# A change to a kernel

A Trainium2 kernel in raw Bass. Each change is traced through the code before it is run; then its result is given, and at the end why.

## The inputs

From the reference program:

~~~python
kernel_name = 'mk_seq_preln_d1_jaxref_r8_9956cf'
_drawn_inputs = setup_inputs
def setup_inputs(seed: int=0):
    np.random.seed(seed)
    _w = jnp.asarray
    def _L0_attn_setup():
        import jax, jax.numpy as jnp
        import numpy as np
        NUM_HEADS = 16
        EPS = 1e-06
        def _split_heads(t, h):
            b, s, d = t.shape
            return t.reshape(b, s, h, d // h).transpose(0, 2, 1, 3)
        key = jax.random.key(seed)
        ks = jax.random.split(key, 6)
        b, s, d = (4, 512, 128)
        scale = 1.0 / np.sqrt(d)
        return {'x': jax.random.normal(ks[0], (b, s, d), dtype=jnp.float32), 'wq': jax.random.normal(ks[1], (d, d), dtype=jnp.float32) * scale, 'wk': jax.random.normal(ks[2], (d, d), dtype=jnp.float32) * scale, 'wv': jax.random.normal(ks[3], (d, d), dtype=jnp.float32) * scale, 'wo': jax.random.normal(ks[4], (d, d), dtype=jnp.float32) * scale, 'bo': jnp.zeros((d,), dtype=jnp.float32)}
    _L0_attn_in = _L0_attn_setup()
    def _L0_ffn_setup():
        import jax, jax.numpy as jnp
        import numpy as np
        D_MODEL = 128
        N_EXPERTS = 16
        TOP_K = 2
        EXPERT_DIM = 128
        SHARED_DIM = 256
        B, T = (2, 128)
        key = jax.random.key(seed)
        ks = jax.random.split(key, 7)
        std = 0.02
        return {'x': jax.random.normal(ks[0], (B, T, D_MODEL), dtype=jnp.float32), 'router_w': jax.random.normal(ks[1], (N_EXPERTS, D_MODEL), dtype=jnp.float32) * std, 'gate_up_w': jax.random.normal(ks[2], (N_EXPERTS, D_MODEL, 2 * EXPERT_DIM), dtype=jnp.float32) * std, 'down_w': jax.random.normal(ks[3], (N_EXPERTS, EXPERT_DIM, D_MODEL), dtype=jnp.float32) * std, 'shared_gate_w': jax.random.normal(ks[4], (SHARED_DIM, D_MODEL), dtype=jnp.float32) * std, 'shared_up_w': jax.random.normal(ks[5], (SHARED_DIM, D_MODEL), dtype=jnp.float32) * std, 'shared_down_w': jax.random.normal(ks[6], (D_MODEL, SHARED_DIM), dtype=jnp.float32) * std}
    _L0_ffn_in = _L0_ffn_setup()
    _d = {'L0_attn_x': _L0_attn_in['x'], 'L0_attn_wq': _L0_attn_in['wq'], 'L0_attn_wk': _L0_attn_in['wk'], 'L0_attn_wv': _L0_attn_in['wv'], 'L0_attn_wo': _L0_attn_in['wo'], 'L0_attn_bo': _L0_attn_in['bo'], 'L0_ffn_router_w': _L0_ffn_in['router_w'], 'L0_ffn_gate_up_w': _L0_ffn_in['gate_up_w'], 'L0_ffn_down_w': _L0_ffn_in['down_w'], 'L0_ffn_shared_gate_w': _L0_ffn_in['shared_gate_w'], 'L0_ffn_shared_up_w': _L0_ffn_in['shared_up_w'], 'L0_ffn_shared_down_w': _L0_ffn_in['shared_down_w']}
    _x0 = _d['L0_attn_x']
    _d['L0_attn_x'] = jax.random.normal(jax.random.fold_in(jax.random.key(seed), 1), (16, 256, 128), dtype=_x0.dtype)
    del _x0
    return _d
def setup_inputs(seed=0):
    import zlib
    import numpy as np
    out = dict(_drawn_inputs(seed))
    spreads = {'L0_attn_bo': (0.0, 0.1)}
    factors = {'L0_attn_wq': 3.425,
     'L0_ffn_router_w': 8.0,
     'L0_ffn_gate_up_w': 8.0,
     'L0_ffn_down_w': 8.0,
     'L0_ffn_shared_gate_w': 6.899,
     'L0_ffn_shared_up_w': 6.837,
     'L0_ffn_shared_down_w': 6.81}
    for name, (base, spread) in spreads.items():
        noise = np.random.default_rng([zlib.crc32(name.encode()), seed]).standard_normal(out[name].shape)
        drawn = base * np.exp(spread * noise) if base else spread * noise
        out[name] = jnp.asarray(drawn.astype(out[name].dtype))
    for name, factor in factors.items():
        out[name] = (out[name] * factor).astype(out[name].dtype)
    return out
~~~

## The kernel

This version passes the check below. Parts that the changes do not touch are left out, as marked.

~~~python
import concourse.bass as bass
from concourse import mybir
from contextlib import ExitStack
P = 128
D = 128
HEADS = 16
HD = D // HEADS
BATCHES, SEQ = 16, 256
TOKENS = BATCHES * SEQ
EXPERTS, TOP_K = 16, 2
EXP_DIM = 128
SHARED = 256
LN_EPS, ATT_EPS = 1e-5, 1e-6
QUAD = 4
QTOK = QUAD * P
NQ = TOKENS // QTOK
SPQ = QTOK // SEQ
RK = D + HEADS
REGION = TOKENS + P
REGION_BLOCKS = REGION // P
ROW = D + 2
SKIP = 1 << 20
PAIRS = TOP_K * TOKENS
MAX_BLOCKS = PAIRS // P + EXPERTS - 1
BODY = 16
TURNS = -(-MAX_BLOCKS // BODY)
# ... lines 27 to 34 stand in the diff
C_BASE = C_IOTA + EXPERTS
C_SLOT = C_BASE + EXPERTS
C_CUM = C_SLOT + 1
C_ALL = C_CUM + 2 * EXPERTS
W_Q, W_KV, W_O, W_R = 0, D, 3 * D, 4 * D
W_ALL = 4 * D + EXPERTS
F_GU = 0
F_DN = EXPERTS * 2 * EXP_DIM
F_SG = F_DN + EXPERTS * D
F_SU = F_SG + SHARED
F_SD = F_SU + SHARED
F_ALL = F_SD + SHARED // P * D
def preln_block(nc, x, w_att, bo, w_ffn, consts, tokid, out):
    F32, BF16 = mybir.dt.float32, mybir.dt.bfloat16
    U32, I32 = mybir.dt.uint32, mybir.dt.int32
# ... lines 50 to 52 left out
    with ExitStack() as ctx:
        def sb(name, shape, dt=F32):
            return ctx.enter_context(nc.sbuf_tensor(name, shape, dt))
# ... lines 56 to 61 left out
        res_v = results.rearrange("(k q b p j) c -> k q p b (j c)", k=TOP_K, b=SPQ, p=P, j=2)
        X = sb("X", [P, NQ * QTOK])
        X1 = sb("X1", [P, NQ * QTOK])
        ZT = sb("ZT", [P, NQ * QTOK])
# ... lines 66 to 68 left out
        TOK = sb("TOK", [P, NQ * QUAD * TOP_K], U32)
# ... lines 70 to 76 left out
        a_stat = sb("a_stat", [P, QUAD, 6])
        a_mv = sb("a_mv", [P, QUAD, 2])
        a_rs = sb("a_rs", [P, 6, QUAD])
# ... lines 80 to 87 left out
        V = sb("V", [P, 2, QUAD, D + 4])
# ... lines 89 to 93 left out
        c_stat = sb("c_stat", [P, QUAD, 6])
        c_mv = sb("c_mv", [P, QUAD, 2])
        c_rs = sb("c_rs", [P, 6, QUAD])
        Z = sb("Z", [P, 2, QUAD, TOP_K, ROW])
        zT = sb("zT", [P, QTOK])
        top = sb("top", [P, QUAD, 8])
        top_i = sb("top_i", [P, QUAD, 8], U32)
        onehot = sb("onehot", [P, QUAD, TOP_K, EXPERTS])
# ... lines 102 to 105 left out
        slot_k = sb("slot_k", [P, QUAD, TOP_K, EXPERTS])
        ROWS = sb("ROWS", [P, 2, QUAD, TOP_K], U32)
        gate_e = sb("gate_e", [P, QUAD, TOP_K])
        gate_1 = sb("gate_1", [P, QUAD, TOP_K])
        pad = sb("pad", [P, ROW])
        pad_at = sb("pad_at", [1, EXPERTS], I32)
        nb_a = sb("nb_a", [EXPERTS, P], I32)
        nb_b = sb("nb_b", [EXPERTS, P], I32)
        nb = sb("nb", [EXPERTS, P])
        before = sb("before", [P, EXPERTS])
        before_nb = sb("before_nb", [P, EXPERTS])
        blk = sb("blk", [P, 8])
        table_f = sb("table_f", [P, 2])
        table_b = sb("table_b", [1, LEAD + P], I32)
        table_e = sb("table_e", [1, LEAD + P], I32)
        XS = sb("XS", [P, BODY, ROW])
        Y = sb("Y", [P, BODY, D])
        xT = sb("xT", [P, 2, P])
# ... lines 124 to 131 stand in the diff
        pQ = pb("pQ", [P, 512])
        pKVN = pb("pKVN", [P, QUAD, 256])
        pKV = pb("pKV", [P, 2, 256])
        pN = pb("pN", [P, QUAD, 256])
        pZ = pb("pZ", [P, 512])
        pO = pN[:, 0:2, :].rearrange("p a c -> p (a c)")
        pL = pZ[:, 0:QUAD * EXPERTS].rearrange("p (t e) -> p t e", e=EXPERTS)
        pR = pZ[:, 128:128 + QUAD * EXPERTS].rearrange("p (t e) -> p t e", e=EXPERTS)
        pX = pT[:, 0:P]
        pGU = [pQ, pZ]
        pHT = pKV[:, 0, 0:P]
        pY = pKVN[:, 0, 0:D]
        pSG = pKVN[:, 2:4, :].rearrange("p a c -> p (a c)")
        pSU = pN[:, 0:2, :].rearrange("p a c -> p (a c)")
        pSD = pN[:, 2, :]
        s_cn, s_wa, s_wf = sem("s_cn"), sem("s_wa"), sem("s_wf")
        waited = sem("waited")
        s_x = sem("s_x")
        s_ones, s_tri, s_bo, s_bo_all = sem("s_ones"), sem("s_tri"), sem("s_bo"), sem("s_bo_all")
        s_xb = sem("s_xb")
        a_stats, a_aggr, a_rstd, a_norm = sem("a_stats"), sem("a_aggr"), sem("a_rstd"), sem("a_norm")
        a_ln, a_y, a_n1, a_n2 = sem("a_ln"), sem("a_y"), sem("a_n1"), sem("a_n2")
        a_shift = sem("a_shift")
        c_ln, c_y, c_n1, c_n2 = sem("c_ln"), sem("c_y"), sem("c_n1"), sem("c_n2")
        a_T, a_xT, a_q, a_kv = sem("a_T"), sem("a_xT"), sem("a_q"), sem("a_kv")
        a_rk, a_ek, a_rq, a_eq, a_v = sem("a_rk"), sem("a_ek"), sem("a_rq"), sem("a_eq"), sem("a_v")
        a_kf, a_qf = sem("a_kf"), sem("a_qf")
        b_kv, b_mask1, b_mask, b_num = sem("b_kv"), sem("b_mask1"), sem("b_mask"), sem("b_num")
        b_den, b_rden, b_att = sem("b_den"), sem("b_rden"), sem("b_att")
        b_T, b_aT, b_wo = sem("b_T"), sem("b_aT"), sem("b_wo")
        c_x1, c_stats, c_aggr, c_rstd = sem("c_x1"), sem("c_stats"), sem("c_aggr"), sem("c_rstd")
        c_z, c_zdup, c_T, c_zT, c_zT2 = sem("c_z"), sem("c_zdup"), sem("c_T"), sem("c_zT"), sem("c_zT2")
        c_lg, c_top, c_idx = sem("c_lg"), sem("c_top"), sem("c_idx")
        c_oh, c_ch, c_rank, c_chq, c_cha = sem("c_oh"), sem("c_ch"), sem("c_rank"), sem("c_chq"), sem("c_cha")
        c_slot, c_slotk, c_rows = sem("c_slot"), sem("c_slotk"), sem("c_rows")
        c_ge, c_g1, c_pay = sem("c_ge"), sem("c_g1"), sem("c_pay")
# ... lines 168 to 175 left out
        h_gu, h_silu, h_h, h_d, h_add = sem("h_gu"), sem("h_silu"), sem("h_h"), sem("h_d"), sem("h_add")
        yl = [sem("yl0"), sem("yl1")]
        c_sum, c_out, s_out = sem("c_sum"), sem("c_out"), sem("s_out")
        def wait(eng, semaphore, count):
            if not isinstance(count, int) or count > 0:
                eng.wait_ge(semaphore, count)
        def quad(t, q):
            return t[:, bass.ds(q * QTOK, QTOK)]
        def steps(eng, step):
            for s in range(3):
                step(s, s % 2)
            with eng.Fori(0, 2) as it:
                for u in range(2):
                    step(it * 2 + (3 + u), (3 + u) % 2)
            for s in range(7, NQ + 2):
                step(s, s % 2)
        def wait_apart(eng, semaphore, count):
            eng.wait_ge(semaphore, count)
            eng.sem_inc(waited, 1)
        def has(s, lag):
            return not isinstance(s, int) or 0 <= s - lag < NQ
        def values(eng, row, start, count, most):
            return nc.values_load_multi_w_load_instructions(
                row[0:1, bass.ds(start, count)], engines=(eng.engine,), min_val=0, max_val=most,
                skip_runtime_bounds_check_because="the table is clamped where it is made")[1]
        def pads(eng, half):
            n = EXPERTS // 2
            for at in values(eng, pad_at, half * n, n, EXPERTS * REGION - P):
                eng.dma_start(routed[bass.ds(at, P), :], pad[:, :]).then_inc(t_pads, 16)
        block = ctx.enter_context(nc.Block())
        @block.sync
        def _(sp):
            sp.dma_start(quad(X, 0).rearrange("p (b f) -> p b f", b=SPQ), x_v[0]).then_inc(s_x, 16)
            sp.dma_start(bo_row[0:1, :], bo).then_inc(s_bo, 16)
            sp.wait_ge(s_x, 16)
            with sp.Fori(1, NQ) as q:
                sp.dma_start(quad(X, q).rearrange("p (b f) -> p b f", b=SPQ),
                             x_v[bass.ds(q, 1)].rearrange("o p b f -> (o p) b f")).then_inc(s_x, 16)
                wait_apart(sp, s_x, q * 16 + 16)
# ... lines 215 to 218 left out
            for s_ in scat:
                sp.wait_ge(s_, 16 * QUAD * TOP_K * NQ // 2)
            sp.wait_ge(t_table, 2)
            def load(it):
                at = values(sp, table_b, it * BODY + LEAD, BODY, EXPERTS * REGION_BLOCKS)
                for j in range(BODY):
                    wait(sp, ysc[j], it * 16)
                    sp.dma_start(XS[:, j, :], routed[bass.ds(at[j] * P, P), :]).then_inc(xs[j], 16)
            load(0)
            with sp.Fori(1, TURNS) as it:
                load(it)
            for s_ in ysc:
                sp.wait_ge(s_, 16 * TURNS)
            def load_y(q, par):
                for k in range(TOP_K):
                    sp.dma_start(YL[:, par, k, :].rearrange("p (b f) -> p b f", b=SPQ),
                                 res_v[k, bass.ds(q, 1)].rearrange("o p b f -> (o p) b f")
# ... lines 236 to 238 left out
            with sp.Fori(1, NQ // 2) as it:
                for par in range(2):
                    sp.wait_ge(c_sum, it * 2 + (par - 1))
                    load_y(it * 2 + par, par)
            sp.wait_ge(s_out, 16 * NQ)
        @block.gpsimd
        def _(pool):
            pool.wait_ge(s_bo_all, 2)
            bo_q = bo_all[:, :].unsqueeze(1).to_broadcast([P, QUAD, D])
            with pool.Fori(0, NQ) as q:
                pool.wait_ge(s_x, q * 16 + 16)
                nc.gpsimd.tensor_tensor(quad(X1, q).rearrange("p (t c) -> p t c", t=QUAD),
                                        quad(X, q).rearrange("p (t c) -> p t c", t=QUAD),
                                        bo_q, ALU.add).then_inc(s_xb, 1)
            def dispatch(q, par):
                pool.wait_ge(c_rows, q + 1)
                pool.wait_ge(c_pay, q + 1)
                wait_apart(pool, c_zdup, q + 1)
                for t in range(QUAD):
                    for k in range(TOP_K):
                        nc.gpsimd.indirect_dma_start(
                            routed, bass.IndirectOffsetOnAxis(ap=ROWS[:, par, t, k:k + 1], axis=0),
                            Z[:, par, t, k, :], None).then_inc(scat[par], 16)
            with pool.Fori(0, NQ // 2) as it:
                for par in range(2):
                    dispatch(it * 2 + par, par)
            with pool.Fori(0, TURNS) as it:
                for j in range(BODY):
                    wait_apart(pool, s_y, it * BODY + (j + 1))
                    nc.gpsimd.indirect_dma_start(
                        results, bass.IndirectOffsetOnAxis(ap=XS[:, j, D:D + 1].bitcast(U32), axis=0),
                        Y[:, j, :], None, bounds_check=PAIRS - 1, oob_is_err=False).then_inc(ysc[j], 16)
            with pool.Fori(0, NQ // 2) as it:
                for par in range(2):
                    pool.wait_ge(yl[par], it * 32 + 32)
                    nc.gpsimd.tensor_tensor(ysum[:, par, :], YL[:, par, 0, :], YL[:, par, 1, :],
                                            ALU.add).then_inc(c_sum, 1)
                    pool.wait_ge(c_out, it * 2 + (par + 1))
        @block.scalar
        def _(act):
            act.dma_start(CN[:, :], consts).then_inc(s_cn, 16)
            act.dma_start(WA[:, :], w_att).then_inc(s_wa, 16)
            act.dma_start(TOK[:, :], tokid).then_inc(s_cn, 16)
            act.dma_start(WF[:, :], w_ffn).then_inc(s_wf, 16)
            def rstd(mv, rs, aggr, ln, y, q):
                act.wait_ge(aggr, q + 1)
                nc.scalar.activation(rs[:, 0, :], mv[:, :, 1], ACT.Ln, bias=eps[:, 0:1]).then_inc(ln, 1)
                act.wait_ge(ln, q + 1)
                nc.scalar.activation(rs[:, 1, :], rs[:, 0, :], ACT.Exp, scale=-0.5).then_inc(y, 1)
            act.preload_act_table_set("natural_log_exp_and_others")
            rstd(a_mv, a_rs, a_aggr, a_ln, a_y, 0)
            def norm1(q, par):
                act.wait_ge(a_shift, q + 1)
                wait(act, a_T, q - 1)
                for t in range(QUAD):
                    i = nc.scalar.activation(XN[:, par, t, :], X[:, bass.ds(q * QTOK + t * D, D)], ACT.Identity,
                                             bias=a_rs[:, 5, t:t + 1], scale=a_rs[:, 4, t:t + 1])
# ... lines 296 to 320 stand in the diff
                    nc.scalar.copy(V[:, par, :, 0:D], pKVN[:, :, D:2 * D]).then_inc(a_v, 1)
# ... lines 322 to 346 stand in the diff
                wait(act, s_h, n - 1)
                nc.scalar.activation(sg[:, j % 2, :], pGU[j % 2][:, 0:EXP_DIM], ACT.Silu).then_inc(s_silu, 1)
# ... lines 349 to 370 stand in the diff
                        scaled(n - 3, (j - 3) % BODY)
            body(0, True)
            with act.Fori(1, TURNS) as it:
                body(it, False)
# ... lines 375 to 384 stand in the diff
            nc.vector.memset(ones[:, :], 1.0)
            nc.vector.memset(chosen_all[:, :], 0.0)
            nc.vector.memset(table_e[0:1, 0:LEAD], 0).then_inc(t_table, 1)
            nc.vector.memset(eps[:, :], LN_EPS)
            nc.vector.memset(pad[:, :], 0.0).then_inc(t_pad, 1)
            nc.vector.memset(V[:, :, :, D:D + 1], 1.0).then_inc(s_ones, 1)
            dve.wait_ge(t_pad, 1)
            nc.vector.memset(pad[:, D:D + 1].bitcast(U32), SKIP).then_inc(s_ones, 1)
            dve.wait_ge(s_cn, 32)
# ... lines 394 to 429 stand in the diff
                                                c_mv[:, t, 0:1], c_rs[:, 4, t:t + 1], ALU.subtract, ALU.mult)
                i.then_inc(c_z, 1)
            def mask(q):
                dve.wait_ge(b_kv, q + 1)
                wait(dve, b_num, q)
                nc.vector.tensor_tensor(
                    KV[:, :, 0:D], pKV[:, :, 0:D],
                    CN[:, C_MASK:C_MASK + D].unsqueeze(1).to_broadcast([P, SPQ, D]), ALU.mult).then_inc(b_mask1, 1)
                nc.vector.tensor_tensor(
                    KV[:, :, D:RK], pKV[:, :, D:D + 1].to_broadcast([P, SPQ, HEADS]),
                    CN[:, C_MASK + D:C_MASK + RK].unsqueeze(1).to_broadcast([P, SPQ, HEADS]),
                    ALU.mult).then_inc(b_mask, 1)
            def attend(q):
                dve.wait_ge(b_num, q + 1)
                nc.vector.tensor_scalar(den[:, :, :], pN[:, :, D:RK], ATT_EPS, None, ALU.add).then_inc(b_den, 1)
                dve.wait_ge(b_den, q + 1)
                nc.vector.reciprocal(rden[:, :, :], den[:, :, :]).then_inc(b_rden, 1)
                dve.wait_ge(b_rden, q + 1)
                wait(dve, b_T, q)
                nc.vector.tensor_tensor(
# ... lines 450 to 459 stand in the diff
                                               ALU.add, ALU.max).then_inc(a_kf, 1)
            def route(q, par):
                wait_apart(dve, c_lg, q + 1)
# ... lines 463 to 486 stand in the diff
                nc.vector.tensor_tensor(
                    slot[:, :, :], pR,
                    CN[:, C_BASE:C_BASE + EXPERTS].unsqueeze(1).to_broadcast([P, QUAD, EXPERTS]), ALU.add).then_inc(c_slot, 1)
                dve.wait_ge(c_chq, q + 1)
                nc.vector.tensor_tensor(chosen_all[:, :], chosen_all[:, :], chosen_q[:, :], ALU.add).then_inc(c_cha, 1)
                dve.wait_ge(c_slot, q + 1)
                nc.vector.tensor_tensor(slot_k[:, :, :, :], onehot[:, :, :, :],
                                        slot[:, :, :].unsqueeze(2).to_broadcast([P, QUAD, TOP_K, EXPERTS]),
                                        ALU.mult).then_inc(c_slotk, 1)
                dve.wait_ge(c_slotk, q + 1)
# ... lines 497 to 525 stand in the diff
                dve.wait_ge(s_Tx, n + 1)
                wait(dve, s_gu, n - 1)
                nc.vector.tensor_copy(xT[:, j % 2, :], pX).then_inc(s_xT, 1)
            def hidden(n, j):
                dve.wait_ge(s_silu, n + 1)
                wait(dve, s_Th, n - 1)
                nc.vector.tensor_tensor(h[:, j % 2, :], pGU[j % 2][:, EXP_DIM:2 * EXP_DIM], sg[:, j % 2, :],
                                        ALU.mult).then_inc(s_h, 1)
            def hidden_t(n, j):
# ... lines 535 to 544 stand in the diff
                nc.vector.tensor_tensor(x1, pSD, x1, ALU.add).then_inc(h_add, 1)
            dve.wait_ge(t_cnt, 1)
            cnt = pZ[0:EXPERTS, 0:P]
            nc.vector.tensor_scalar(nb_a[:, :], cnt, float(P - 1), None, ALU.add).then_inc(t_nba, 1)
            nc.vector.tensor_tensor(pad_at[0:1, :], pZ[0:1, 256:256 + EXPERTS], CN[0:1, C_BASE:C_BASE + EXPERTS],
                                    ALU.add).then_inc(t_pad, 1)
            dve.wait_ge(t_nba, 1)
# ... lines 552 to 558 stand in the diff
            slot_id = CN[:, C_SLOT:C_SLOT + 1]
            nc.vector.tensor_scalar(before[:, :], cum, slot_id, None, ALU.is_le).then_inc(t_v, 1)
            dve.wait_ge(t_v, 1)
            nc.vector.tensor_tensor(before_nb[:, :], before[:, :], nbs, ALU.mult).then_inc(t_v, 1)
            nc.vector.tensor_reduce(blk[:, 0:1], before[:, :], AX.X, ALU.add).then_inc(t_v, 1)
            dve.wait_ge(t_v, 3)
            nc.vector.tensor_reduce(blk[:, 1:2], before_nb[:, :], AX.X, ALU.add).then_inc(t_v, 1)
            nc.vector.tensor_scalar(blk[:, 2:3], blk[:, 0:1], float(REGION_BLOCKS), slot_id, ALU.mult, ALU.add).then_inc(t_v, 1)
            nc.vector.tensor_scalar(table_f[:, 1:2], blk[:, 0:1], float(EXPERTS - 1), None, ALU.min)
# ... lines 568 to 590 stand in the diff
                    if not (first and j < 2):
                        hidden_t(n - 2, (j - 2) % BODY)
            body(0, True)
            with dve.Fori(1, TURNS) as it:
                body(it, False)
# ... lines 596 to 607 stand in the diff
            pe.wait_ge(s_bo, 16)
            pe.wait_ge(s_cn, 32)
            pe.wait_ge(s_wa, 16)
            def step(s, par):
                par1 = 1 - par
                if has(s, 0):
                    pe.wait_ge(a_norm, s + 1)
                    wait(pe, b_aT, s - 1)
                    wait(pe, a_xT, s)
                    for t in range(QUAD):
                        i = nc.tensor.transpose(pT[:, t * P:(t + 1) * P], XN[:, par, t, :], ident)
                    i.then_inc(a_T, 1)
                if has(s, 1):
                    q = s - 1
                    pe.wait_ge(a_kf, q + 1)
                    pe.wait_ge(a_v, q + 1)
                    wait(pe, b_mask, q)
                    for b in range(SPQ):
                        for j in range(2):
                            i = nc.tensor.matmul(pKV[:, b, 0:D + 1], KF[:, par1, 2 * b + j, :],
                                                 V[:, par1, 2 * b + j, 0:D + 1], start=(j == 0), stop=(j == 1))
                    i.then_inc(b_kv, 1)
                if has(s, 0):
                    pe.wait_ge(a_xT, s + 1)
                    wait(pe, a_qf, s)
                    nc.tensor.matmul(pQ[:, :], WA[:, W_Q:W_Q + D], XNT[:, par, :], start=True, stop=True).then_inc(a_q, 1)
                if has(s, 1):
# ... lines 635 to 637 left out
                    wait(pe, b_att, q)
                    wait(pe, c_x1, q)
                    for t in range(QUAD):
                        i = nc.tensor.matmul(pN[:, t, 0:RK], QF[:, par1, t * P:(t + 1) * P], KV[:, t // 2, :],
                                             start=True, stop=True)
                    i.then_inc(b_num, 1)
                if has(s, 0):
                    wait(pe, a_kf, s)
                    wait(pe, a_v, s)
                    for t in range(QUAD):
                        i = nc.tensor.matmul(pKVN[:, t, :], XNT[:, par, t * P:(t + 1) * P], WA[:, W_KV:W_KV + 2 * D],
                                             start=True, stop=True)
                    i.then_inc(a_kv, 1)
                if has(s, 2):
                    q = s - 2
                    pe.wait_ge(c_z, q + 1)
                    wait(pe, c_slot, q)
                    for t in range(QUAD):
                        i = nc.tensor.transpose(pZ[:, t * P:(t + 1) * P], Z[:, par, t, 0, 0:D], ident)
                    i.then_inc(c_T, 1)
                if has(s, 1):
# ... lines 659 to 663 left out
                if has(s, 2):
                    q = s - 2
                    pe.wait_ge(c_zT, q + 1)
                    for t in range(QUAD):
                        i = nc.tensor.matmul(pL[:, t, :], zT[:, t * P:(t + 1) * P], WA[:, W_R:W_R + EXPERTS],
                                             start=True, stop=True)
                    i.then_inc(c_lg, 1)
                if has(s, 1):
# ... lines 672 to 677 left out
                if has(s, 2):
                    q = s - 2
                    pe.wait_ge(c_ch, q + 1)
                    wait(pe, c_cha, q)
# ... lines 682 to 692 left out
            def rows_t(n, it, j):
                pe.wait_ge(xs[j], it * 16 + 16)
                wait(pe, s_xT, n)
                nc.tensor.transpose(pX, XS[:, j, 0:D], ident).then_inc(s_Tx, 1)
            def gate_up(n, j, e):
                pe.wait_ge(s_xT, n + 1)
                wait(pe, s_h, n - 1)
                nc.tensor.matmul(pGU[j % 2][:, 0:2 * EXP_DIM], xT[:, j % 2, :],
                                 WF[:, bass.ds(e * (2 * EXP_DIM) + F_GU, 2 * EXP_DIM)], start=True, stop=True).then_inc(s_gu, 1)
            def hidden_t(n, j):
                pe.wait_ge(s_h, n + 1)
                wait(pe, s_hT, n)
                nc.tensor.transpose(pHT, h[:, j % 2, :], ident).then_inc(s_Th, 1)
            def down(n, j, e):
                pe.wait_ge(s_hT, n + 1)
                wait(pe, s_y, n)
                nc.tensor.matmul(pY, hT[:, j % 2, :], WF[:, bass.ds(e * D + F_DN, D)], start=True, stop=True).then_inc(s_D, 1)
            def shared_gu(i):
                wait(pe, h_h, i)
                zt = ZT[:, bass.ds(i * HALF, HALF)]
                for f in range(2):
# ... lines 714 to 736 stand in the diff
                    if not (first and j < 2):
                        hidden_t(n - 2, (j - 2) % BODY)
                    if not (first and j < 3):
                        down(n - 3, (j - 3) % BODY, e[j - 3 + LEAD])
            pe.wait_ge(c_cha, NQ)
            pe.wait_ge(c_slot, NQ)
            nc.tensor.matmul(pZ[0:EXPERTS, 0:P], chosen_all[:, :], ones[:, :], start=True, stop=True)
            nc.tensor.matmul(pZ[0:1, 256:256 + EXPERTS], ones[:, 0:1], chosen_all[:, :], start=True, stop=True).then_inc(t_cnt, 1)
            pe.wait_ge(s_wf, 16)
            pe.wait_ge(c_zT2, NQ)
            shared_gu(0)
            pe.wait_ge(t_nb, 1)
# ... lines 749 to 765 stand in the diff
                body(it, False)
            e = values(pe, table_e, BLOCKS, LEAD, EXPERTS - 1)
            gate_up(BLOCKS - 1, BODY - 1, e[LEAD - 1])
            hidden_t(BLOCKS - 2, BODY - 2)
            down(BLOCKS - 3, BODY - 3, e[LEAD - 3])
# ... lines 771 to 776 stand in the diff
    import concourse.bacc as bacc
    from concourse.bass_utils import run_bass_kernel_spmd
    f32 = np.float32
    t = lambda a: np.asarray(a).T
    w_att = np.ascontiguousarray(np.concatenate(
        [t(L0_attn_wq), t(L0_attn_wk), t(L0_attn_wv), t(L0_attn_wo), t(L0_ffn_router_w)], axis=1))
    gate_up = np.asarray(L0_ffn_gate_up_w).transpose(1, 0, 2).reshape(D, -1)
    down = np.asarray(L0_ffn_down_w).transpose(1, 0, 2).reshape(EXP_DIM, -1)
    s_down = t(L0_ffn_shared_down_w).reshape(SHARED // P, P, D).transpose(1, 0, 2).reshape(P, -1)
    w_ffn = np.ascontiguousarray(np.concatenate(
        [gate_up, down, t(L0_ffn_shared_gate_w), t(L0_ffn_shared_up_w), s_down], axis=1))
    i, c = np.arange(P)[:, None], np.arange(P)[None, :]
    e = np.arange(EXPERTS)[None, :]
    consts = np.zeros((P, C_ALL), f32)
# ... lines 791 to 799 left out
    q, b, j, k = np.meshgrid(np.arange(NQ), np.arange(SPQ), np.arange(2), np.arange(TOP_K), indexing="ij")
# ... lines 801 to 815 left out
~~~

## The check

Each version is built for the chip and then run in the instruction-level simulator with its race detector on. The run must end, and the outputs must be finite and agree with the reference within bounds. A version can fail by a data race, a semaphore race, a deadlock, NaN or inf, wrong values, a read of memory that it has not written, or a refusal by the build. The simulator fills memory that was never written with NaN and refuses most reads of bytes that still belong to an earlier tile. The race detector takes semaphore waits and drains, with what follows from them, as order. Queue order serves between TensorE's matmuls and transposes, except in the row-tile case below; on another engine it does not order a compute instruction's write after an earlier compute instruction's read, whatever the distance. It also counts as data races, when nothing orders them, two engines on one PSUM bank and 32-partition quadrant, reads included; two matmuls from different row tiles of one tiling mode into one bank and quadrant; and two Pool instructions in which different Q7 cores both read or both write the same 16 partitions, the cores being counted from each operand's start partition. A wait on an engine's compute instruction covers its earlier compute instructions. Most reads of SBUF or PSUM bytes last written under another tensor's name are refused, padding included.

## Change 1, to the kernel above

~~~diff
--- before.py
+++ after.py
@@ -27,8 +27,8 @@
 BLOCKS = TURNS * BODY
 HALF = 2 * P
 HALVES = TOKENS // HALF
-PER_TURN = 2
-AHEAD = HALVES - PER_TURN * TURNS
+AHEAD = 5
+AFTER = AHEAD + TURNS
 LEAD = 4
 C_IDENT, C_TRI, C_MASK = 0, P, 2 * P
 C_IOTA = C_MASK + RK
@@ -124,8 +124,8 @@
         sg = sb("sg", [P, 2, EXP_DIM])
         h = sb("h", [P, 2, EXP_DIM])
         hT = sb("hT", [P, 2, P])
-        sh_s = sb("sh_s", [P, 2, 2 * HALF])
-        sh_h = sb("sh_h", [P, 2, 2 * HALF])
+        sh_s = sb("sh_s", [P, 2 * HALF])
+        sh_h = sb("sh_h", [P, 2 * HALF])
         YL = sb("YL", [P, 2, TOP_K, QTOK])
         ysum = sb("ysum", [P, 2, QTOK])
         pT = pb("pT", [P, 512])
@@ -296,25 +296,22 @@
                 i.then_inc(a_norm, 1)
             norm1(0, 0)
             def step(s, par):
-                par1, par2 = 1 - par, par
-                if has(s, 0):
+                this, att_, last = has(s, 0), has(s, 1), has(s, 2)
+                coming = not isinstance(s, int) or s + 1 < NQ
+                if this:
                     act.wait_ge(a_T, s + 1)
                     wait(act, a_kv, s - 1)
                     nc.scalar.copy(XNT[:, par, :], pT[:, :]).then_inc(a_xT, 1)
-                if has(s, 2):
-                    q = s - 2
-                    rstd(c_mv, c_rs, c_aggr, c_ln, c_y, q)
-                if not isinstance(s, int) or s + 1 < NQ:
-                    rstd(a_mv, a_rs, a_aggr, a_ln, a_y, s + 1)
-                if has(s, 2):
-                    act.wait_ge(c_z, q + 1)
-                    nc.scalar.copy(Z[:, par2, :, 1, 0:D], Z[:, par2, :, 0, 0:D]).then_inc(c_zdup, 1)
-                if has(s, 0):
                     act.wait_ge(a_q, s + 1)
                     nc.scalar.activation(rq[:, :], pQ[:, :], ACT.Relu, scale=-1.0).then_inc(a_rq, 1)
                     act.wait_ge(a_rq, s + 1)
                     wait(act, a_qf, s)
                     nc.scalar.activation(eq[:, :], rq[:, :], ACT.Exp, scale=-1.0).then_inc(a_eq, 1)
+                if coming:
+                    rstd(a_mv, a_rs, a_aggr, a_ln, a_y, s + 1)
+                if last:
+                    rstd(c_mv, c_rs, c_aggr, c_ln, c_y, s - 2)
+                if this:
                     act.wait_ge(a_kv, s + 1)
                     nc.scalar.activation(rk[:, :, :], pKVN[:, :, 0:D], ACT.Relu, scale=-1.0).then_inc(a_rk, 1)
                     wait(act, b_kv, s - 1)
@@ -322,25 +319,29 @@
                     act.wait_ge(a_rk, s + 1)
                     wait(act, a_kf, s)
                     nc.scalar.activation(ek[:, :, :], rk[:, :, :], ACT.Exp, scale=-1.0).then_inc(a_ek, 1)
-                if has(s, 2):
+                if last:
                     q = s - 2
                     act.wait_ge(c_T, q + 1)
                     wait(act, c_lg, q)
                     nc.scalar.copy(zT[:, :], pZ[:, :]).then_inc(c_zT, 1)
-                    act.wait_ge(c_zT, q + 1)
-                    nc.scalar.copy(quad(ZT, q), zT[:, :]).then_inc(c_zT2, 1)
-                if has(s, 1):
+                if att_:
                     q = s - 1
                     act.wait_ge(b_T, q + 1)
                     wait(act, b_wo, q)
                     nc.scalar.copy(attT[:, :], pT[:, :]).then_inc(b_aT, 1)
-                if not isinstance(s, int) or s + 1 < NQ:
-                    norm1(s + 1, par1)
-                if has(s, 2):
+                if last:
                     q = s - 2
                     act.wait_ge(c_top, q + 1)
                     wait(act, c_g1, q)
                     nc.scalar.activation(gate_e[:, :, :], top[:, :, 0:TOP_K], ACT.Exp, scale=-1.0).then_inc(c_ge, 1)
+                if coming:
+                    norm1(s + 1, 1 - par)
+                if last:
+                    q = s - 2
+                    act.wait_ge(c_z, q + 1)
+                    nc.scalar.copy(Z[:, par, :, 1, 0:D], Z[:, par, :, 0, 0:D]).then_inc(c_zdup, 1)
+                    act.wait_ge(c_zT, q + 1)
+                    nc.scalar.copy(quad(ZT, q), zT[:, :]).then_inc(c_zT2, 1)
             steps(act, step)
             def silu(n, j):
                 act.wait_ge(s_gu, n + 1)
@@ -349,22 +350,20 @@
             def scaled(n, j):
                 act.wait_ge(s_D, n + 1)
                 nc.scalar.activation(Y[:, j, :], pY, ACT.Copy, scale=XS[:, j, D + 1:D + 2]).then_inc(s_y, 1)
-            def shared(i, par):
+            def shared(i):
                 act.wait_ge(h_gu, i + 1)
-                wait(act, h_h, i - 1)
-                nc.scalar.activation(sh_s[:, par, :], pSG, ACT.Silu).then_inc(h_silu, 1)
-            shared(0, 0)
+                wait(act, h_h, i)
+                nc.scalar.activation(sh_s[:, :], pSG, ACT.Silu).then_inc(h_silu, 1)
+            shared(0)
             act.wait_ge(t_pad, 2)
             pads(act, 1)
-            shared(1, 1)
-            with act.Fori(1, AHEAD // 2) as it:
-                for par in range(2):
-                    shared(it * 2 + par, par)
+            with act.Fori(1, AHEAD) as i:
+                shared(i)
             def body(it, first):
                 for j in range(BODY):
                     n = it * BODY + j
-                    if j % 8 == 2:
-                        shared(it * 2 + (AHEAD + j // 8), j // 8)
+                    if j == 2:
+                        shared(it + AHEAD)
                     if not (first and j < 1):
                         silu(n - 1, (j - 1) % BODY)
                     if not (first and j < 3):
@@ -375,10 +374,17 @@
             silu(BLOCKS - 1, BODY - 1)
             for k in range(3):
                 scaled(BLOCKS - 3 + k, BODY - 3 + k)
-            with act.Fori(0, NQ) as q:
+            def store(q):
                 act.wait_ge(c_out, q + 1)
                 act.dma_start(out_v[bass.ds(q, 1)].rearrange("o p b f -> (o p) b f"),
                               quad(X1, q).rearrange("p (b f) -> p b f", b=SPQ)).then_inc(s_out, 16)
+            shared(AFTER)
+            shared(AFTER + 1)
+            with act.Fori(0, HALVES - AFTER - 2) as q:
+                shared(q + (AFTER + 2))
+                store(q)
+            with act.Fori(HALVES - AFTER - 2, NQ) as q:
+                store(q)
         @block.vector
         def _(dve):
             nc.vector.memset(ones_row[:, :], 1.0)
@@ -394,36 +400,33 @@
             nc.vector.tensor_copy(tri[:, :], CN[:, C_TRI:C_TRI + P]).then_inc(s_tri, 1)
             dve.wait_ge(s_bo_all, 1)
             nc.vector.tensor_copy(bo_all[:, :], pQ[:, 0:D]).then_inc(s_bo_all, 1)
-            def norm_stats(src, stat, mv, stats, aggr, q):
+            def bn_stats(src, stat, stats, q):
                 for t in range(QUAD):
                     i = nc.vector.bn_stats(stat[:, t, :], src[:, bass.ds(q * QTOK + t * D, D)])
                 i.then_inc(stats, 1)
+            def bn_aggr(stat, mv, stats, aggr, q):
                 wait_apart(dve, stats, q + 1)
                 for t in range(QUAD):
                     i = nc.vector.bn_aggr(mv[:, t, :], stat[:, t, :])
                 i.then_inc(aggr, 1)
-            def newton(mv, rs, y, n1, n2, rstd, q):
+            def newton1(mv, rs, y, n1, q):
                 dve.wait_ge(y, q + 1)
                 nc.vector.scalar_tensor_tensor(rs[:, 2, :], mv[:, :, 1], LN_EPS, rs[:, 1, :], ALU.add, ALU.mult).then_inc(n1, 1)
+            def newton2(rs, n1, n2, q):
                 dve.wait_ge(n1, q + 1)
                 nc.vector.scalar_tensor_tensor(rs[:, 3, :], rs[:, 2, :], -0.5, rs[:, 1, :], ALU.mult, ALU.mult).then_inc(n2, 1)
+            def newton3(rs, n2, rstd, q):
                 dve.wait_ge(n2, q + 1)
                 nc.vector.scalar_tensor_tensor(rs[:, 4, :], rs[:, 3, :], 1.5, rs[:, 1, :], ALU.add, ALU.mult).then_inc(rstd, 1)
-                dve.wait_ge(rstd, q + 1)
-            def stats1(q):
-                wait_apart(dve, s_x, q * 16 + 16)
-                norm_stats(X, a_stat, a_mv, a_stats, a_aggr, q)
-            def scales1(q):
-                newton(a_mv, a_rs, a_y, a_n1, a_n2, a_rstd, q)
+            def shift1(q):
+                dve.wait_ge(a_rstd, q + 1)
                 nc.vector.scalar_tensor_tensor(a_rs[:, 5, :], a_mv[:, :, 0], -1.0, a_rs[:, 4, :], ALU.mult, ALU.mult).then_inc(a_shift, 1)
             def residual(q):
                 dve.wait_ge(b_wo, q + 1)
                 dve.wait_ge(s_xb, q + 1)
                 nc.vector.tensor_tensor(quad(X1, q), pO, quad(X1, q), ALU.add).then_inc(c_x1, 1)
-                wait_apart(dve, c_x1, q + 1)
-                norm_stats(X1, c_stat, c_mv, c_stats, c_aggr, q)
             def norm2(q, par, turn):
-                newton(c_mv, c_rs, c_y, c_n1, c_n2, c_rstd, q)
+                dve.wait_ge(c_rstd, q + 1)
                 wait(dve, scat[par], turn)
                 for t in range(QUAD):
                     i = nc.vector.tensor_scalar(Z[:, par, t, 0, 0:D], X1[:, bass.ds(q * QTOK + t * D, D)],
@@ -450,10 +453,11 @@
                     att[:, :, :].rearrange("p t (h d) -> p t h d", d=HD),
                     pN[:, :, 0:D].rearrange("p t (h d) -> p t h d", d=HD),
                     rden[:, :, :].unsqueeze(3).to_broadcast([P, QUAD, HEADS, HD]), ALU.mult).then_inc(b_att, 1)
-            def features(q, par):
+            def features_q(q, par):
                 dve.wait_ge(a_eq, q + 1)
                 wait(dve, b_num, q - 1)
                 nc.vector.scalar_tensor_tensor(QF[:, par, :], pQ[:, :], 1.0, eq[:, :], ALU.add, ALU.max).then_inc(a_qf, 1)
+            def features_k(q, par):
                 dve.wait_ge(a_ek, q + 1)
                 wait(dve, b_kv, q - 1)
                 nc.vector.scalar_tensor_tensor(KF[:, par, :, :], pKVN[:, :, 0:D], 1.0, ek[:, :, :],
@@ -463,24 +467,25 @@
                 for t in range(QUAD):
                     i = nc.vector.max(top[:, t, :], pL[:, t, :])
                 i.then_inc(c_top, 1)
+                nc.vector.tensor_copy(Z[:, par, :, :, D].bitcast(U32),
+                                      TOK[:, bass.ds(q * QUAD * TOP_K, QUAD * TOP_K)].rearrange("p (t k) -> p t k", k=TOP_K))
                 wait_apart(dve, c_top, q + 1)
                 for t in range(QUAD):
                     i = nc.vector.max_index(top_i[:, t, :], top[:, t, :], pL[:, t, :])
                 i.then_inc(c_idx, 1)
+                dve.wait_ge(c_ge, q + 1)
+                nc.vector.tensor_scalar(gate_1[:, :, :], gate_e[:, :, :], 1.0, None, ALU.add).then_inc(c_g1, 1)
                 dve.wait_ge(c_idx, q + 1)
                 nc.vector.tensor_tensor(
                     onehot[:, :, :, :],
                     CN[:, C_IOTA:C_IOTA + EXPERTS].unsqueeze(1).unsqueeze(1).to_broadcast([P, QUAD, TOP_K, EXPERTS]),
                     top_i[:, :, 0:TOP_K].unsqueeze(3).to_broadcast([P, QUAD, TOP_K, EXPERTS]),
                     ALU.is_equal).then_inc(c_oh, 1)
+                dve.wait_ge(c_g1, q + 1)
+                nc.vector.reciprocal(Z[:, par, :, :, D + 1], gate_1[:, :, :]).then_inc(c_pay, 1)
                 dve.wait_ge(c_oh, q + 1)
                 nc.vector.tensor_tensor(chosen[:, :, :], onehot[:, :, 0, :], onehot[:, :, 1, :], ALU.add).then_inc(c_ch, 1)
-                dve.wait_ge(c_ge, q + 1)
-                nc.vector.tensor_scalar(gate_1[:, :, :], gate_e[:, :, :], 1.0, None, ALU.add).then_inc(c_g1, 1)
-                nc.vector.tensor_copy(Z[:, par, :, :, D].bitcast(U32),
-                                      TOK[:, bass.ds(q * QUAD * TOP_K, QUAD * TOP_K)].rearrange("p (t k) -> p t k", k=TOP_K))
-                dve.wait_ge(c_g1, q + 1)
-                nc.vector.reciprocal(Z[:, par, :, :, D + 1], gate_1[:, :, :]).then_inc(c_pay, 1)
+                dve.wait_ge(c_ch, q + 1)
                 with nc.allow_low_precision("counts up to 32 are exact in bfloat16"):
                     nc.vector.tensor_reduce(chosen_q[:, :], chosen[:, :, :].rearrange("p t e -> p e t"), AX.X, ALU.add).then_inc(c_chq, 1)
                 dve.wait_ge(c_rank, q + 1)
@@ -497,29 +502,58 @@
                 with nc.allow_low_precision("row numbers are whole and below 2 ** 24"):
                     nc.vector.tensor_reduce(ROWS[:, par, :, :], slot_k[:, :, :, :], AX.X, ALU.add).then_inc(c_rows, 1)
             def step(s, par):
-                if has(s, 2):
+                this, att_, last = has(s, 0), has(s, 1), has(s, 2)
+                coming = not isinstance(s, int) or s + 1 < NQ
+                if last:
                     residual(s - 2)
-                if has(s, 1):
+                if att_:
                     mask(s - 1)
-                if not isinstance(s, int) or s + 1 < NQ:
-                    stats1(s + 1)
-                if has(s, 2):
+                if coming:
+                    wait_apart(dve, s_x, (s + 1) * 16 + 16)
+                    bn_stats(X, a_stat, a_stats, s + 1)
+                if last:
+                    wait_apart(dve, c_x1, s - 1)
+                    bn_stats(X1, c_stat, c_stats, s - 2)
+                if coming:
+                    bn_aggr(a_stat, a_mv, a_stats, a_aggr, s + 1)
+                if last:
+                    bn_aggr(c_stat, c_mv, c_stats, c_aggr, s - 2)
+                if this:
+                    features_q(s, par)
+                if coming:
+                    newton1(a_mv, a_rs, a_y, a_n1, s + 1)
+                if last:
+                    newton1(c_mv, c_rs, c_y, c_n1, s - 2)
+                if coming:
+                    newton2(a_rs, a_n1, a_n2, s + 1)
+                if last:
+                    newton2(c_rs, c_n1, c_n2, s - 2)
+                if coming:
+                    newton3(a_rs, a_n2, a_rstd, s + 1)
+                if last:
+                    newton3(c_rs, c_n2, c_rstd, s - 2)
+                if coming:
+                    shift1(s + 1)
+                if last:
                     q = s - 2
                     turn = (q // 2) * 128 if isinstance(q, int) else dve_turn(s, par)
                     norm2(q, par, turn)
-                if has(s, 1):
+                if att_:
                     attend(s - 1)
-                if has(s, 0):
-                    features(s, par)
-                if not isinstance(s, int) or s + 1 < NQ:
-                    scales1(s + 1)
-                if has(s, 2):
+                if this:
+                    features_k(s, par)
+                if last:
                     route(s - 2, par)
             def dve_turn(s, par):
                 q = s - 2
                 return (q - 1) * 64 if par == 1 else q * 64
-            stats1(0)
-            scales1(0)
+            wait_apart(dve, s_x, 16)
+            bn_stats(X, a_stat, a_stats, 0)
+            bn_aggr(a_stat, a_mv, a_stats, a_aggr, 0)
+            newton1(a_mv, a_rs, a_y, a_n1, 0)
+            newton2(a_rs, a_n1, a_n2, 0)
+            newton3(a_rs, a_n2, a_rstd, 0)
+            shift1(0)
             dve.wait_ge(s_tri, 1)
             steps(dve, step)
             def rows(n, j):
@@ -535,10 +569,10 @@
                 dve.wait_ge(s_Th, n + 1)
                 wait(dve, s_D, n - 1)
                 nc.vector.tensor_copy(hT[:, j % 2, :], pHT).then_inc(s_hT, 1)
-            def shared_h(i, par):
+            def shared_h(i):
                 dve.wait_ge(h_silu, i + 1)
-                wait(dve, h_d, i - 1)
-                nc.vector.tensor_tensor(sh_h[:, par, :], pSU, sh_s[:, par, :], ALU.mult).then_inc(h_h, 1)
+                wait(dve, h_d, i)
+                nc.vector.tensor_tensor(sh_h[:, :], pSU, sh_s[:, :], ALU.mult).then_inc(h_h, 1)
             def shared_add(i):
                 dve.wait_ge(h_d, i + 1)
                 x1 = X1[:, bass.ds(i * HALF, HALF)]
@@ -552,7 +586,7 @@
             nc.vector.tensor_single_scalar(nb_b[:, :], nb_a[:, :], 7, ALU.arith_shift_right).then_inc(t_nbb, 1)
             dve.wait_ge(t_nbb, 1)
             nc.vector.tensor_copy(nb[:, :], nb_b[:, :]).then_inc(t_nb, 1)
-            shared_h(0, 0)
+            shared_h(0)
             dve.wait_ge(t_cum, 1)
             cum = pZ[:, 0:EXPERTS]
             nbs = pZ[:, EXPERTS:2 * EXPERTS]
@@ -568,23 +602,22 @@
             dve.wait_ge(t_v, 5)
             nc.vector.tensor_scalar(table_f[:, 0:1], blk[:, 2:3], blk[:, 1:2], float(EXPERTS * REGION_BLOCKS),
                                     ALU.subtract, ALU.min).then_inc(t_tab, 1)
+            shared_h(1)
             dve.wait_ge(t_row, 1)
             nc.vector.tensor_copy(table_b[0:1, LEAD:], pZ[0:1, P:2 * P])
             nc.vector.tensor_copy(table_e[0:1, LEAD:], pZ[0:1, 2 * P:3 * P]).then_inc(t_table, 1)
             shared_add(0)
-            shared_h(1, 1)
-            shared_add(1)
-            with dve.Fori(1, AHEAD // 2) as it:
-                for par in range(2):
-                    shared_h(it * 2 + par, par)
-                    shared_add(it * 2 + par)
+            with dve.Fori(1, AHEAD - 1) as i:
+                shared_h(i + 1)
+                shared_add(i)
+            shared_add(AHEAD - 1)
             def body(it, first):
                 for j in range(BODY):
                     n = it * BODY + j
-                    if j % 8 == 2:
-                        shared_h(it * 2 + (AHEAD + j // 8), j // 8)
-                    if j % 8 == 5:
-                        shared_add(it * 2 + (AHEAD + j // 8))
+                    if j == 2:
+                        shared_h(it + AHEAD)
+                    if j == 5:
+                        shared_add(it + AHEAD)
                     rows(n, j)
                     if not (first and j < 1):
                         hidden(n - 1, (j - 1) % BODY)
@@ -596,12 +629,24 @@
             hidden(BLOCKS - 1, BODY - 1)
             hidden_t(BLOCKS - 2, BODY - 2)
             hidden_t(BLOCKS - 1, BODY - 1)
-            dve.wait_ge(h_add, HALVES)
-            with dve.Fori(0, NQ // 2) as it:
+            def total(q, par):
+                dve.wait_ge(c_sum, q + 1)
+                nc.vector.tensor_tensor(quad(X1, q), quad(X1, q), ysum[:, par, :], ALU.add).then_inc(c_out, 1)
+            dve.wait_ge(h_add, AFTER)
+            shared_h(AFTER)
+            with dve.Fori(0, 2) as it:
                 for par in range(2):
-                    q = it * 2 + par
-                    dve.wait_ge(c_sum, q + 1)
-                    nc.vector.tensor_tensor(quad(X1, q), quad(X1, q), ysum[:, par, :], ALU.add).then_inc(c_out, 1)
+                    shared_h(it * 2 + (par + AFTER + 1))
+                    shared_add(it * 2 + (par + AFTER))
+                    total(it * 2 + par, par)
+            for q in range(4, NQ):
+                i = AFTER + q
+                if i + 1 < HALVES:
+                    shared_h(i + 1)
+                if i < HALVES:
+                    shared_add(i)
+                dve.wait_ge(h_add, min(2 * q + 2, i + 1))
+                total(q, q % 2)
         @block.tensor
         def _(pe):
             pe.wait_ge(s_ones, 2)
@@ -714,23 +759,23 @@
                     nc.tensor.matmul(pSG[:, f * HALF:(f + 1) * HALF], WF[:, F_SG + f * P:F_SG + (f + 1) * P], zt, start=True, stop=True)
                     l = nc.tensor.matmul(pSU[:, f * HALF:(f + 1) * HALF], WF[:, F_SU + f * P:F_SU + (f + 1) * P], zt, start=True, stop=True)
                 l.then_inc(h_gu, 1)
-            def shared_d(i, par):
+            def shared_d(i):
                 pe.wait_ge(h_h, i + 1)
                 wait(pe, h_add, i)
                 for t in range(2):
                     for f in range(2):
                         l = nc.tensor.matmul(pSD[:, t * D:(t + 1) * D],
-                                             sh_h[:, par, f * HALF + t * P:f * HALF + (t + 1) * P],
+                                             sh_h[:, f * HALF + t * P:f * HALF + (t + 1) * P],
                                              WF[:, F_SD + f * D:F_SD + (f + 1) * D], start=(f == 0), stop=(f == 1))
                 l.then_inc(h_d, 1)
             def body(it, first):
                 e = values(pe, table_e, it * BODY, BODY + LEAD, EXPERTS - 1)
                 for j in range(BODY):
                     n = it * BODY + j
-                    if j % 8 == 1:
-                        shared_gu(it * 2 + (AHEAD + j // 8))
-                    if j % 8 == 4:
-                        shared_d(it * 2 + (AHEAD + j // 8), j // 8)
+                    if j == 1:
+                        shared_gu(it + AHEAD)
+                    if j == 4:
+                        shared_d(it + AHEAD)
                     rows_t(n, it, j)
                     if not (first and j < 1):
                         gate_up(n - 1, (j - 1) % BODY, e[j - 1 + LEAD])
@@ -749,17 +794,16 @@
             pe.wait_ge(t_pad, 2)
             nc.tensor.matmul(pZ[:, 0:2 * EXPERTS], nb[:, :], CN[0:EXPERTS, C_CUM:C_CUM + 2 * EXPERTS],
                              start=True, stop=True).then_inc(t_cum, 1)
-            shared_d(0, 0)
+            shared_gu(1)
             pe.wait_ge(t_tab, 1)
             for a in range(2):
                 i = nc.tensor.matmul(pZ[0:1, 128 + a * P:128 + (a + 1) * P], table_f[:, a:a + 1], ident, start=True, stop=True)
             i.then_inc(t_row, 1)
-            shared_gu(1)
-            shared_d(1, 1)
-            with pe.Fori(1, AHEAD // 2) as it:
-                for par in range(2):
-                    shared_gu(it * 2 + par)
-                    shared_d(it * 2 + par, par)
+            shared_d(0)
+            with pe.Fori(1, AHEAD - 1) as i:
+                shared_gu(i + 1)
+                shared_d(i)
+            shared_d(AHEAD - 1)
             pe.wait_ge(t_table, 2)
             body(0, True)
             with pe.Fori(1, TURNS) as it:
@@ -771,6 +815,11 @@
             hidden_t(BLOCKS - 1, BODY - 1)
             down(BLOCKS - 2, BODY - 2, e[LEAD - 2])
             down(BLOCKS - 1, BODY - 1, e[LEAD - 1])
+            shared_gu(AFTER)
+            with pe.Fori(AFTER, HALVES - 1) as i:
+                shared_gu(i + 1)
+                shared_d(i)
+            shared_d(HALVES - 1)
 def kernel(L0_attn_x, L0_attn_wq, L0_attn_wk, L0_attn_wv, L0_attn_wo, L0_attn_bo, L0_ffn_router_w,
            L0_ffn_gate_up_w, L0_ffn_down_w, L0_ffn_shared_gate_w, L0_ffn_shared_up_w, L0_ffn_shared_down_w):
     import numpy as np
~~~

### Trace

1. The hunks, in order.
- Constants: `AHEAD = 5`, `AFTER = AHEAD + TURNS`. PAIRS = 8192, MAX_BLOCKS = 79, TURNS = 5, BLOCKS = 80, HALVES = 16, NQ = 8, so AFTER = 10.
- `sh_s`, `sh_h` lose their parity dimension.
- Scalar `step` is reordered: eq early, both `rstd` calls next, gate_e before `norm1`, the Z duplicate and ZT copy last.
- Scalar `shared(i)`, its loops, and the stores split 4 + 4.
- Vector norm helpers are split into bn_stats, bn_aggr, newton1..3 and shift1; features are split into q and k.
- `route` is reordered, with an added wait on `c_ch`.
- Vector `step` is interleaved and its prologue rewritten.
- `shared_h`/`shared_add` follow the new schedule, with `total` interleaved in the tail.
- Tensor `shared_d`, body, prologue and tail follow suit.

2. Index coverage of the shared expert. Scalar: 0, then 1..4, body `it + 5` = 5..9, then 10, 11, and `q + 12` for q = 0..3 = 12..15. Vector `shared_h`: 0, 1, 2..4, 5..9, 10, `it*2+par+11` = 11..14, and 15 at q = 4. `shared_add`: 0, 1..3, 4, 5..9, 10..13, 14, 15. Tensor `shared_gu`: 0, 1, 2..4, 5..9, 10, 11..15; `shared_d`: 0, 1..3, 4, 5..9, 10..14, 15. Each engine does 0..15 once in order, so h_gu, h_silu, h_h, h_d and h_add all reach 16.

3. Does the single sh_s/sh_h hold? Scalar overwrites sh_s after `wait(act, h_h, i)`, when `shared_h(i-1)` has read it. Vector overwrites sh_h after `wait(dve, h_d, i)`, when `shared_d(i-1)` has read it. pSU is rewritten after h_h >= i (the wait in `shared_gu`), which also implies the Silu read of pSG finished. pSD is guarded by `wait(pe, h_add, i)`. Banks: pSU is pN's first bank and pSD its second; pSG is pKVN's second and pY its first. gu(i+1) therefore does not meet the read of pSD.

4. Prologue deadlock? Vector runs `shared_h(1)` before `t_row`; it needs h_silu 2 and h_d 1. Tensor issues gu(1) (needs h_h 1, given by `shared_h(0)`), waits t_tab (incremented before `shared_h(1)`), issues the row matmuls, then `shared_d(0)`. Scalar `shared(1)` follows t_pad 2, already given. No cycle. In the loop with i = 1, gu(2) needs h_h 2, d(1) needs h_add 1, and `shared_h(2)` needs h_d 2. With i = 3 the order is gu(4), d(3), then d(4) outside.

5. Body, turn 0: gu(5) at j=1, Silu and `shared_h(5)` at j=2, d(5) at j=4, add at j=5. Turn 4 handles 9. `shared_h(it+5)` needs h_d of the previous turn's j=4, long issued.

6. Tail. Vector waits h_add 10, then `shared_h(10)`. First trip: h(11) needs d(10), which follows gu(11), which needs h_h 11; met. add(10), `total(0)` needs c_sum 1; its supply needs only the expert scatters. Scalar `shared(12)` precedes `store(0)`, so h(12) is not held up. At q = 3, h(14) needs `shared(14)`, after store(1), c_out 2; met. h(15) needs `shared(15)`, after store(2), c_out 3; met.

7. Does `total` read finished halves? total(0..4) need halves 0..9, covered by h_add >= 10. q = 5 waits min(12, 16) = 12, q = 6 waits 14, q = 7 waits min(16, 18) = 16. Later adds touch other halves than a stored quad. Stores: 4 + 4 = 8, s_out = 128, as waited for.

8. Write-after-read between two compute instructions on one engine other than TensorE needs more than queue order. a_mv: `bn_aggr(s+1)` overwrites what `shift1(s)` read; `wait_apart(dve, stats, q + 1)` waits on a later vector instruction and covers it, even at s = 0. Scalar's Ln read of a_mv ended before the a_y that newton1 awaited. a_stat: the a_y of the previous quad implies a_aggr. The same chain holds for c_stat and c_mv.

9. a_rs columns 4 and 5 are read by scalar `norm1(s)`. newton3(s+1) follows a_y s+2, incremented by an Exp after `norm1(s)` in scalar order, so the reads are over. a_rs 0 and 1 are rewritten after a_aggr s+2, which follows newton3(s). c_rs 4 is rewritten after later own waits such as c_n2, covering norm2's reads.

10. rq and rk. rq is rewritten after a_q s+1, which needed a_qf s, which needed a_eq s. rk is rewritten after a_kv s+1, which needed a_kf s and so a_ek s. features_q reads pQ after a_eq s+1, so scalar has left the bank; features_k reads pKVN after a_ek, which also covers the V copy.

11. zT is the moved read: `nc.scalar.copy(quad(ZT, q), zT[:, :])` is now last in the step, and the next step overwrites zT. `wait(act, c_lg, q)` covers only tensor's read. What orders scalar's own? For s <= 7, a_xT s+1 comes after the ZT copy and a_q s+1 waits for it. For s = 8 and 9 that part is absent, but `rstd(c_mv, ...)` does `act.wait_ge(ln, q + 1)` on its own newer Ln, which covers the copy. Closed in both forms.

12. Z. The duplicate writes columns 0:D of k = 1; `route` writes columns D and D+1. Disjoint bytes. The duplicate waits c_z, after vector waited scat. The TOK copy precedes the reciprocal, so c_pay covers it, and dispatch still waits c_zdup, c_pay and c_rows.

13. Route. gate_1 is read after c_g1; chosen after c_ch. onehot, top_i and chosen are rewritten after own waits on c_slotk, c_oh and c_chq. top is rewritten after c_ge of the previous quad. pL reads end before c_ch, so tensor's rank write into the same bank is ordered after them.

14. Deadlock in the middle, s = 4. Vector: residual(2) (b_wo 3, tensor step 3), mask(3), stats, features_q (a_eq 5). Scalar gives a_eq before either rstd. newton needs a_y 6 and c_y 3, whose aggregates precede features_q. norm2 frees Z's transposes; attend needs b_num 4; features_k needs a_ek 5, after kvn. Scalar then zT, attT, gate_e (c_top 3), norm1(5). Vector's wait for c_ge sits before c_ch, yet gate_e needs only c_top and b_T, both issued by tensor ahead of its c_ch wait. The omitted tensor lines 635-637 and 659-663 are not guessed at. At s = 8 and 9 parts fall away and add no wait.

15. Weighing. No certain or possible fault was found. The riskiest access is the overwrite of zT after the delayed ZT copy, closed by a_q in ordinary steps and by `act.wait_ge(ln, q + 1)` in the last two. SBUF shrinks by 4 KiB per partition and operand kinds are unchanged. The forecast is a pass.

Verdict before the run: it passes the check (chance of passing: 90 in 100).

### Result

The version passed the check.

## Why change 1 passed

A near version failed with a data race:

~~~text
PsumBankConflict: PSUM bank conflict (core 0): DVE READ(pKVN) and the earlier Activation READ(pKVN) both use PSUM bank 2, partitions 0-31, and nothing orders them: the earlier instruction is Activation instruction #18 and engine DVE is only synchronized with Activation instructions through #17.
Prior Instruction I-786 : ACT TensorCopy out=[dt.float32@V_set:[[1056, 128], [132, 4], [1, 128]]] in=[dt.float32@pKVN_set+128:[[1024, 128], [256, 4], [1, 128]]]  update:S[a_v]++1
[cut]
~~~

From that version to this one:

~~~diff
--- before.py
+++ after.py
@@ -315,4 +315,6 @@
                     act.wait_ge(a_kv, s + 1)
                     nc.scalar.activation(rk[:, :, :], pKVN[:, :, 0:D], ACT.Relu, scale=-1.0).then_inc(a_rk, 1)
+                    wait(act, b_kv, s - 1)
+                    nc.scalar.copy(V[:, par, :, 0:D], pKVN[:, :, D:2 * D]).then_inc(a_v, 1)
                     act.wait_ge(a_rk, s + 1)
                     wait(act, a_kf, s)
@@ -323,7 +325,4 @@
                     wait(act, c_lg, q)
                     nc.scalar.copy(zT[:, :], pZ[:, :]).then_inc(c_zT, 1)
-                if this:
-                    wait(act, b_kv, s - 1)
-                    nc.scalar.copy(V[:, par, :, 0:D], pKVN[:, :, D:2 * D]).then_inc(a_v, 1)
                 if att_:
                     q = s - 1
~~~

The easiest place to break is PSUM `pKVN`. Scalar reads it twice (`rk`, then the `V` copy), and Vector's `features_k` reads it too. Vector's only printed guard there against Scalar is `dve.wait_ge(a_ek, q + 1)`; it never waits on `a_v`. A wait on an engine's compute instruction covers its earlier compute instructions. In this version `nc.scalar.copy(V[:, par, :, 0:D], pKVN[:, :, D:2 * D]).then_inc(a_v, 1)` stands before the `ek` activation that increments `a_ek`, so one wait covers both reads of the bank.

The near version moved that copy below the `zT` copy, after `a_ek`. Its message names that `TensorCopy` as Activation instruction #18, reading `pKVN` and updating `a_v`, while Vector is synchronized only through #17. The Vector side is likely the `KF` read in `features_k`; the cut message does not name its instruction. The columns differ, but PSUM is guarded by bank and quadrant. The stated check counts read against read. The Trainium skill's PSUM page says of the chip that such reads, when two engines make them at the same time, raise `PSUM_COLLISION` and mostly return wrong data. The near version's harm on a chip was not run.

The trace in hindsight. The forecast was right. Step 10 decided it: it closed `features_k` with `a_ek`, "which also covers the V copy", exactly the order that the near version lost. Step 15 ranked the delayed `zT` read as riskiest, with a sound closure in step 11; the near version shows the `pKVN` pair was at least as fragile. Recounted: `AFTER` 10, halves 0..15 once on each engine, `h_add` waits 12, 14 and 16, 4 KiB saved. One detail is false: step 14 says that `c_top` and `b_T` are both issued by Tensor, but `c_top` is incremented by Vector's own `nc.vector.max` in `route`. Its conclusion stands, because Vector issues that instruction before it waits for `c_ge`, and the instruction needs only Tensor's `c_lg`, which comes ahead of the `c_ch` wait. Step 14 also rested partly on left-out Tensor lines, for the place where `b_wo` is incremented; the pass settles that doubt and the absence of a deadlock in the simulator.

To carry over. When reordering one engine's instructions that read a PSUM bank, check that each still precedes the increment on which the bank's other reader waits, even if both only read and use different columns.
